# A change to a kernel

A Trainium2 kernel in Tile for eight cores. Each change is traced through the code before it is run; then its result is given, and at the end why.

## The inputs

From the reference program:

~~~python
kernel_name = 'mk_vit_tower_postln_d1_tok_img256_r4_409163'
~~~

The reference program's inputs, by name, type and shape, before any split over the cores:

~~~text
x: bfloat16 [8, 64, 128, 64]
L0_tok_W: bfloat16 [64, 1152]
L0_ffn_router_w: bfloat16 [8, 64]
L0_ffn_w1: bfloat16 [8, 64, 64]
L0_ffn_b1: bfloat16 [8, 64]
L0_ffn_w2: bfloat16 [8, 64, 64]
L0_ffn_b2: bfloat16 [8, 64]
~~~

## The kernel

This version passes the check below.

~~~python
import math
import numpy as np
import concourse.bass as bass
from concourse import mybir
F32 = mybir.dt.float32
BF = mybir.dt.bfloat16
AF = mybir.ActivationFunctionType
OP = mybir.AluOpType
AX = mybir.AxisListType
ALL = [list(range(8))]
C = 64
NT = 8
E = 8
OW = 65
VW = 66
NORM_FLOOR = 1e-24
LN_EPS = 1e-5
LN_SHIFT = 24
SYM = (1, 2, 3)
def input_shard_spec():
    return {"x": (("core_a", "core_b", "hbm"), None, None, None)}
def bc(ap, n):
    k = len(ap.shape)
    return ap.unsqueeze(k).to_broadcast([*ap.shape, n])
def dft_rows():
    import ml_dtypes
    p, f = np.arange(16), np.arange(9)
    ang = 2 * np.pi * np.outer(f, p) / 16
    d = np.concatenate([np.cos(ang), -np.sin(ang)]) / 4.0
    hi = d.astype(ml_dtypes.bfloat16)
    lo = (d - hi.astype(np.float64)).astype(ml_dtypes.bfloat16)
    rows = np.zeros((4, 32, 2, 16), ml_dtypes.bfloat16)
    rows[:, :18, 0], rows[:, :18, 1] = hi, lo
    return rows.reshape(128, 32)
def kernel(tc, ins, outs):
    nc = tc.nc
    x, W = ins["x"], ins["L0_tok_W"]
    rw, w1, b1, w2, b2 = (ins["L0_ffn_" + k] for k in ("router_w", "w1", "b1", "w2", "b2"))
    out = outs[0]
    dft = nc.inline_tensor(dft_rows(), name="dft_rows")
    pid = nc.partition_id()
    with (
        tc.tile_pool(name="const", bufs=1) as cp,
        tc.tile_pool(name="work", bufs=1) as wp,
        tc.tile_pool(name="e", bufs=4) as ep,
        tc.tile_pool(name="pss", bufs=2, space=bass.MemoryType.PSUM) as pss,
        tc.tile_pool(name="pso", bufs=1, space=bass.MemoryType.PSUM) as pso,
    ):
        nc.scalar.preload_act_table_set("natural_log_exp_and_others")
        wr = cp.tile([128, 16, C], BF, name="wr")
        wv = W[:, :].rearrange("(g d) (r c) -> g r d c", g=4, c=C)
        dsb = cp.tile([128, 2, 16], BF, name="dsb")
        nc.gpsimd.dma_start(out=dsb[:].rearrange("p a b -> p (a b)"), in_=dft[:, :])
        for g in range(4):
            eng = nc.sync if g % 2 == 0 else nc.scalar
            eng.dma_start(out=wr[32 * g : 32 * g + 18], in_=wv[g])
        xt = wp.tile([128, 72, C], BF, name="xt")
        for a, b in ((0, 24), (24, 48), (48, 72)):
            bb = min(b, 64)
            nc.sync.dma_start(out=xt[0:64, a:b, :], in_=x[0, :, a:b, :])
            nc.scalar.dma_start(out=xt[64:128, a:bb, :], in_=x[0, :, 64 + a : 64 + bb, :])
        w1d = cp.tile([128, E, C], BF, name="w1d")
        w1v = w1[:, :, :].rearrange("e d h -> d e h")
        w2p = cp.tile([128, 4, C], BF, name="w2p")
        b2s = cp.tile([8, C], BF, name="b2s")
        b1r = cp.tile([4, 128], BF, name="b1r")
        rwr = cp.tile([8, 2, C], BF, name="rwr")
        warm = cp.tile([128, 512], BF, name="warm")
        nc.vector.memset(warm[:], 0.0)
        shift = cp.tile([128, 1], F32, name="shift")
        nc.vector.memset(shift[:], 0.5 * LN_SHIFT * math.log(2.0))
        vm = wp.tile([128, NT, VW], BF, name="vm")
        nc.vector.memset(vm[:, :, C : C + 1], 5.0)
        idt = cp.tile([128, 128], BF, name="idt")
        nc.gpsimd.memset(idt[:], 0.0)
        nc.gpsimd.affine_select(
            out=idt[:], in_=idt[:], compare_op=OP.not_equal, fill=1.0, base=0, pattern=[[-1, 128]], channel_multiplier=1
        )
        send = wp.tile([128, 8, NT * OW], BF, name="send")
        nc.gpsimd.memset(send[:], 0.0)
        def rsqrt(dst, src):
            nc.scalar.activation(dst, src, AF.Ln, scale=float(2**LN_SHIFT))
            nc.scalar.activation(dst, dst, AF.Exp, scale=-0.5, bias=shift[:])
        wps = pso.tile([128, 512], F32, name="wps", tag="y1")
        for i in range(8):
            nc.tensor.matmul(wps[:], lhsT=warm[:, 0:128], rhs=warm[:], start=True, stop=True)
        weff = cp.tile([128, 16, C], BF, name="weff")
        psw = [pss.tile([128, 2, 512], F32, name="psw", tag="s") for _ in range(2)]
        for d in range(16):
            for part in range(2):
                for g in range(4):
                    rows = slice(32 * g, 32 * g + 18)
                    nc.tensor.matmul(
                        psw[g // 2][0:64, g % 2, d * 16 : d * 16 + 16],
                        lhsT=wr[rows, d, :],
                        rhs=dsb[rows, part, :],
                        start=(part == 0),
                        stop=(part == 1),
                    )
        for g2 in range(2):
            src = psw[g2][0:64, :, 0:256].rearrange("c g (d p) -> c p g d", p=16)
            for hf in range(2):
                dst = weff[64 * hf : 64 * hf + 64, :, 32 * g2 : 32 * g2 + 32].rearrange("c p (g d) -> c p g d", g=2)
                if hf == 0 and g2 == 0:
                    nc.vector.tensor_copy(dst, src)
                else:
                    nc.scalar.copy(dst, src)
        for _ in range(4):
            nc.tensor.matmul(wps[:], lhsT=warm[:, 0:128], rhs=warm[:], start=True, stop=True)
        xq = wp.tile([128, 8, 9, C], BF, name="xq")
        for m0, m1 in ((0, 3), (3, 6), (6, 9)):
            if m1 == 9:
                nc.vector.tensor_copy(xt[64:128, 64:72, :], xt[64:128, 63:64, :].to_broadcast([64, 8, C]))
            nc.vector.tensor_copy(
                xq[:, :, m0:m1, :], xt[:, 8 * m0 : 8 * m1, :].rearrange("c (m q) v -> c q m v", q=8)
            )
        h = wp.tile([128, NT, C], F32, name="h")
        f = wp.tile([128, NT, C], F32, name="f")
        ss = wp.tile([128, NT], F32, name="ss")
        rn = wp.tile([128, NT], F32, name="rn")
        mx = wp.tile([128, NT], F32, name="mx")
        negm = wp.tile([128, NT], F32, name="negm")
        em = wp.tile([128, NT], F32, name="em")
        sq = wp.tile([128, NT, C], F32, name="sq")
        vp = wp.tile([128, NT, OW], BF, name="vp")
        ftd = wp.tile([128, NT, 128], BF, name="ftd")
        mine = wp.tile([128, 4, 128], BF, name="mine")
        def ks(ap, hf):
            return ap.rearrange("p (a k) d -> p a k d", a=2)[:, :, 2 * hf : 2 * hf + 2]
        def ks2(ap, hf):
            return ap.rearrange("p (a k) -> p a k", a=2)[:, :, 2 * hf : 2 * hf + 2]
        def half_tiles(ap, hf):
            return ap.rearrange("p (a k) d -> p a k d", a=2)[:, :, 2 * hf : 2 * hf + 2]
        for hf in range(2):
            psh = pss.tile([128, 2, 8, C], F32, name="psh", tag="s")
            for kk in range(2):
                for p in range(16):
                    for th in range(2):
                        rows = slice(th * 64, th * 64 + 64)
                        m0 = 2 * (2 * hf + kk) + p // 8
                        nc.tensor.matmul(
                            psh[:, th, kk, :],
                            lhsT=xq[rows, p % 8, m0 : m0 + 2, :].rearrange("c m v -> c (m v)"),
                            rhs=weff[rows, p, :],
                            start=(p == 0),
                            stop=(p == 15),
                        )
            if hf == 1:
                for _ in range(7):
                    nc.tensor.matmul(wps[:], lhsT=warm[:, 0:128], rhs=warm[:], start=True, stop=True)
            hp = psh[:, :, 0:2, :]
            nc.scalar.activation(ks(sq[:], hf), hp, AF.Square)
            nc.vector.reduce_sum(out=ks2(ss[:], hf), in_=ks(sq[:], hf), axis=AX.X)
            nc.vector.tensor_scalar_max(ks2(ss[:], hf), ks2(ss[:], hf), NORM_FLOOR)
            rsqrt(ks2(rn[:], hf), ks2(ss[:], hf))
            nc.vector.tensor_mul(ks(vm[:, :, 0:C], hf), hp, bc(ks2(rn[:], hf), C))
            pst = pso.tile([128, 2, 2, 128], BF, name="pst", tag=("t", "ro")[hf])
            for th in range(2):
                for k in range(2):
                    for u in range(2):
                        nc.tensor.transpose(
                            pst[64 * u : 64 * u + 64, th, k, :], vm[:, 4 * th + 2 * hf + k, 0:C], idt[:]
                        )
            nc.vector.tensor_copy(half_tiles(ftd[:], hf), pst[:])
            nc.vector.tensor_mul(ks2(mx[:], hf), ks2(ss[:], hf), ks2(rn[:], hf))
            nc.vector.scalar_tensor_tensor(
                out=ks2(negm[:], hf), in0=ks2(mx[:], hf), scalar=-1.0, in1=ks2(rn[:], hf), op0=OP.mult, op1=OP.mult
            )
            nc.scalar.copy(ks(h[:], hf), hp)
        nc.vector.tensor_copy(mine[0:64], ftd[0:64, 0:4, :])
        nc.vector.tensor_copy(mine[64:128], ftd[64:128, 4:8, :])
        nc.scalar.activation(em[:], negm[:], AF.Exp, scale=-1.0)
        nc.gpsimd.tensor_copy(vm[:, :, C + 1 : C + 2], negm[:].unsqueeze(2))
        nc.gpsimd.tensor_mul(vp[:], vm[:, :, 0:OW], bc(em[:], OW))
        nc.gpsimd.tensor_mul(f[:], h[:], bc(rn[:], C))
        fall = wp.tile([128, 8, 512], BF, name="fall")
        vall = wp.tile([128, 8, NT * VW], BF, name="vall")
        with tc.collective(replica_groups=ALL, shared_outs=[fall[:], vall[:]], sems=2) as cc:
            cc.remote_dma_broadcast_einops(
                fall[:], mine[:].rearrange("p q t -> p (q t)"), remote_sem=cc.sems[0], repeat="R p f -> S p R f"
            )
            cc.remote_dma_broadcast_einops(
                vall[:], vm[:].rearrange("p t w -> p (t w)"), remote_sem=cc.sems[1], repeat="R p f -> S p R f"
            )
            cc.wait_inc(cc.sems[0], 16, acquire=[fall[:]])
            cc.wait_inc(cc.sems[1], 16, acquire=[vall[:]])
        nc.gpsimd.dma_start(out=w1d[0:64], in_=w1v)
        nc.gpsimd.dma_start(out=w1d[64:128], in_=w1v)
        nc.gpsimd.dma_start(out=w2p[:], in_=w2[:, :, :].rearrange("(k e) h d -> (e h) k d", e=2))
        nc.gpsimd.dma_start(out=b2s[:], in_=b2[:, :])
        nc.gpsimd.dma_start(out=b1r[:], in_=b1[:, :].rearrange("(k e) h -> k (e h)", e=2))
        nc.gpsimd.dma_start(out=rwr[:, 0, :], in_=rw[:, :])
        nc.gpsimd.dma_start(out=rwr[:, 1, :], in_=rw[:, :])
        frel = [wp.tile([128, 4, 128], BF, name=f"frel{d}") for d in SYM]
        vrel = [wp.tile([128, NT, VW], BF, name=f"vrel{d}") for d in (*SYM, 4)]
        f4 = wp.tile([128, NT, 128], BF, name="f4")
        for n, d in enumerate((*SYM, 4)):
            slot = bass.ds((pid + d) % 8, 1)
            if d == 4:
                for up in range(2):
                    for th in range(2):
                        nc.sync.dma_start(
                            out=f4[64 * up : 64 * up + 64, 4 * th : 4 * th + 4, :].rearrange("p q t -> p (q t)"),
                            in_=fall[64 * th : 64 * th + 64, slot, :].rearrange("p r f -> p (r f)"),
                        )
            else:
                nc.sync.dma_start(
                    out=frel[n][:].rearrange("p q t -> p (q t)"), in_=fall[:, slot, :].rearrange("p r f -> p (r f)")
                )
            nc.sync.dma_start(
                out=vrel[n][:].rearrange("p t w -> p (t w)"), in_=vall[:, slot, :].rearrange("p r f -> p (r f)")
            )
        negm4 = wp.tile([128, NT], F32, name="negm4")
        em4 = wp.tile([128, NT], F32, name="em4")
        vp4 = wp.tile([128, NT, OW], BF, name="vp4")
        oacc = wp.tile([128, NT, OW], F32, name="oacc")
        units = []
        for blk, d in enumerate((0, *SYM, 4)):
            for t in range(NT):
                units.append((blk, d, t))
        state = {}
        def qk(n):
            blk, d, t = units[n]
            sc = pss.tile([128, 1024], F32, name="sc", tag="s")
            stat = f4 if d == 4 else ftd
            mov = None if d in (0, 4) else frel[blk - 1]
            for u in range(2):
                rows = slice(64 * u, 64 * u + 64)
                nc.tensor.matmul(
                    sc[:, 512 * u : 512 * u + 512],
                    lhsT=stat[rows, t, :],
                    rhs=(ftd[rows, 4 * u : 4 * u + 4, :] if mov is None else mov[rows]).rearrange("p q t -> p (q t)"),
                    start=True,
                    stop=True,
                )
            e = ep.tile([128, NT, 128], BF, name="e")
            bias = (negm4 if d == 4 else negm)[:, t : t + 1]
            nc.scalar.activation(e[:].rearrange("p c t -> p (c t)"), sc[:], AF.Exp, bias=bias)
            state[n] = [e, None]
        yz = {}
        def columns(n):
            blk, d, t = units[n]
            if t == 0:
                yz[blk] = [pso.tile([128, 4, OW], F32, name=f"y{b}", tag=f"y{b}") for b in range(2)]
            e = state[n][0]
            vals = vp4 if d == 4 else vp
            for c in range(NT):
                b, o = divmod(c, 4)
                nc.tensor.matmul(
                    yz[blk][b][:, o, :],
                    lhsT=e[:, c, :],
                    rhs=vals[:, t, :],
                    start=(t == 0 and o == 0),
                    stop=(t == NT - 1),
                    skip_group_check=True,
                )
        def turn(n):
            e = state[n][0]
            tp = pso.tile([128, NT, 128], BF, name="tp", tag="t")
            for c in range(NT):
                nc.tensor.transpose(tp[:, c, :], e[:, c, :], idt[:])
            et = ep.tile([128, NT, 128], BF, name="et")
            nc.vector.tensor_copy(et[:], tp[:])
            state[n][1] = et
        def rows_(n):
            blk, d, t = units[n]
            et = state[n][1]
            ro = pso.tile([128, OW], F32, name="ro", tag="ro")
            for c in range(NT):
                nc.tensor.matmul(
                    ro[:], lhsT=et[:, c, :], rhs=vrel[blk - 1][:, c, 0:OW], start=(c == 0), stop=(c == NT - 1)
                )
            nc.vector.scalar_tensor_tensor(
                out=oacc[:, t, :], in0=ro[:], scalar=em[:, t : t + 1], in1=oacc[:, t, :], op0=OP.mult, op1=OP.add
            )
        def close(blk, d):
            for b in range(2):
                cols = slice(4 * b, 4 * b + 4)
                if d == 0:
                    nc.vector.tensor_copy(oacc[:, cols, :], yz[blk][b][:])
                elif d == 4:
                    nc.vector.tensor_add(out=oacc[:, cols, :], in0=yz[blk][b][:], in1=oacc[:, cols, :])
                else:
                    dst = send[:, bass.ds((pid + d) % 8, 1), b * 4 * OW : (b + 1) * 4 * OW]
                    nc.vector.tensor_copy(
                        dst.rearrange("p r w -> p (r w)"), yz[blk][b][:].rearrange("p o w -> p (o w)")
                    )
        def process(a, late):
            turn(a)
            if late is not None:
                rows_(late)
            columns(a)
            columns(a + 1)
            if a % 8 == 6:
                close(a // 8, units[a][1])
            turn(a + 1)
            rows_(a)
        got = wp.tile([128, 8, NT * OW], BF, name="got")
        n_sym = 8 * len(SYM)
        with tc.manual_schedule(engines={mybir.EngineType.PE, mybir.EngineType.Activation}):
            qk(0)
            qk(1)
            for n in range(8):
                columns(n)
                qk(n + 2)
            close(0, 0)
            late = None
            for a in range(8, 8 + n_sym, 2):
                if a > 8:
                    qk(a)
                    qk(a + 1)
                    process(a - 2, late)
                    late = a - 1
                if a == 16:
                    nc.vector.tensor_copy(negm4[:], vrel[3][:, :, C + 1])
                    nc.scalar.activation(em4[:], negm4[:], AF.Exp, scale=-1.0)
                    nc.vector.tensor_mul(vp4[:], vrel[3][:, :, 0:OW], bc(em4[:], OW))
            first4 = 8 + n_sym
            qk(first4)
            qk(first4 + 1)
            process(first4 - 2, late)
            rows_(first4 - 1)
            with tc.collective(replica_groups=ALL, shared_outs=[got[:]], sems=1) as cc:
                cc.remote_dma_broadcast_einops(got[:], send[:], remote_sem=cc.sems[0], rearrange="R p S f -> S p R f")
                cc.wait_inc(cc.sems[0], 16, acquire=[got[:]])
            for n in range(first4, len(units)):
                columns(n)
                if n + 2 < len(units):
                    qk(n + 2)
            rsum = wp.tile([128, NT * OW], F32, name="rsum")
            gs = [got[:, bass.ds((pid + 8 - d) % 8, 1), :].rearrange("p r w -> p (r w)") for d in SYM]
            nc.gpsimd.tensor_add(out=rsum[:], in0=gs[0], in1=gs[1])
            nc.gpsimd.tensor_add(out=rsum[:], in0=rsum[:], in1=gs[2])
            nc.vector.tensor_add(out=oacc[:], in0=oacc[:], in1=rsum[:].rearrange("p (t w) -> p t w", w=OW))
            close(4, 4)
        idx2 = cp.tile([128, 8], F32, name="idx2")
        res2 = cp.tile([128, C], BF, name="res2")
        nc.gpsimd.tensor_add(out=res2[:], in0=idt[:, 0:64], in1=idt[:, 64:128])
        nc.gpsimd.tensor_scalar(out=res2[:], in0=res2[:], scalar1=2.0, scalar2=1.0, op0=OP.mult, op1=OP.mult)
        sel = cp.tile([8, E, C], BF, name="sel")
        nc.gpsimd.tensor_copy(sel[:], bc(idt[0:8, 0:8], C))
        pt = pso.tile([128, 1024], BF, name="pt", tag="ro")
        nc.tensor.transpose(pt[:, 0:4], b1r[:], idt[0:4, 0:4])
        nc.tensor.transpose(pt[:, 4:12], rwr[:].rearrange("e r d -> e (r d)"), idt[0:8, 0:8])
        b1t = cp.tile([128, 4], F32, name="b1t")
        nc.vector.tensor_copy(b1t[:], pt[:, 0:4])
        rwt = cp.tile([128, 8], BF, name="rwt")
        nc.vector.tensor_copy(rwt[:], pt[:, 4:12])
        rden = wp.tile([128, NT], F32, name="rden")
        fcm = wp.tile([128, NT, C], F32, name="fcm")
        mean = wp.tile([128, NT], F32, name="mean")
        var = wp.tile([128, NT], F32, name="var")
        cen = wp.tile([128, NT, C], F32, name="cen")
        h1 = wp.tile([128, NT, C], F32, name="h1")
        hl = wp.tile([128, NT, 2, C], BF, name="hl")
        psx = pso.tile([128, NT, 128], BF, name="psx", tag="t")
        def layernorm_stats(src, s):
            nc.vector.reduce_sum(out=mean[:, s], in_=src, axis=AX.X)
            nc.vector.tensor_scalar_mul(mean[:, s], mean[:, s], 1.0 / C)
            nc.vector.tensor_sub(out=cen[:, s], in0=src, in1=bc(mean[:, s], C))
            nc.scalar.activation(sq[:, s], cen[:, s], AF.Square)
            nc.vector.reduce_sum(out=var[:, s], in_=sq[:, s], axis=AX.X)
            nc.vector.tensor_scalar(out=var[:, s], in0=var[:, s], scalar1=1.0 / C, scalar2=LN_EPS, op0=OP.mult, op1=OP.add)
            rsqrt(var[:, s], var[:, s])
        for b in range(2):
            s = slice(4 * b, 4 * b + 4)
            nc.vector.reciprocal(rden[:, s], oacc[:, s, C])
            nc.vector.tensor_mul(fcm[:, s], oacc[:, s, 0:C], bc(rden[:, s], C))
            nc.vector.scalar_tensor_tensor(
                out=fcm[:, s], in0=f[:, s], scalar=0.8, in1=fcm[:, s], op0=OP.mult, op1=OP.add
            )
            nc.scalar.activation(sq[:, s], fcm[:, s], AF.Square)
            nc.vector.reduce_sum(out=ss[:, s], in_=sq[:, s], axis=AX.X)
            nc.vector.tensor_scalar_max(ss[:, s], ss[:, s], NORM_FLOOR)
            rsqrt(rn[:, s], ss[:, s])
            nc.vector.tensor_mul(fcm[:, s], fcm[:, s], bc(rn[:, s], C))
            nc.vector.tensor_add(out=fcm[:, s], in0=fcm[:, s], in1=h[:, s])
            layernorm_stats(fcm[:, s], s)
            nc.vector.tensor_mul(h1[:, s], cen[:, s], bc(var[:, s], C))
            nc.vector.tensor_copy(hl[:, s, 0, :], h1[:, s])
            nc.vector.tensor_sub(out=hl[:, s, 1, :], in0=h1[:, s], in1=hl[:, s, 0, :])
            for t in range(4 * b, 4 * b + 4):
                nc.tensor.transpose(psx[:, t, :], hl[:, t].rearrange("p r d -> p (r d)"), idt[:])
        ht = wp.tile([128, NT * 128], BF, name="ht")
        nc.vector.tensor_copy(
            ht[:].rearrange("p (t a v) -> p t a v", a=2, v=C),
            psx[:].rearrange("p t w -> p (t w)").rearrange("p (a t v) -> p t a v", a=2, v=C),
        )
        psl = pso.tile([128, NT, E], F32, name="psl", tag="ro")
        for t in range(NT):
            nc.tensor.matmul(psl[:, t, :], lhsT=ht[:, t * 128 : t * 128 + 128], rhs=rwt[:], start=True, stop=True)
        lg = wp.tile([128, NT, E], F32, name="lg")
        nc.vector.tensor_copy(lg[:], psl[:])
        top = wp.tile([128, NT, 8], F32, name="top")
        for t in range(NT):
            nc.vector.max(out=top[:, t, :], in_=lg[:, t, :])
        pr = wp.tile([128, NT, E], F32, name="pr")
        den = wp.tile([128, NT, E], F32, name="den")
        nc.vector.tensor_sub(out=pr[:], in0=lg[:], in1=top[:, :, 0:1].to_broadcast([128, NT, E]))
        nc.scalar.activation(pr[:], pr[:], AF.Tanh, scale=0.5)
        keep = wp.tile([128, NT, E], F32, name="keep")
        nc.vector.tensor_tensor(out=keep[:], in0=lg[:], in1=top[:, :, 1:2].to_broadcast([128, NT, E]), op=OP.is_ge)
        nc.vector.tensor_scalar(out=den[:], in0=pr[:], scalar1=-1.0, scalar2=1.0, op0=OP.mult, op1=OP.add)
        nc.vector.reciprocal(den[:], den[:])
        nc.vector.scalar_tensor_tensor(out=pr[:], in0=pr[:], scalar=1.0, in1=den[:], op0=OP.add, op1=OP.mult)
        tot = wp.tile([128, NT], F32, name="tot")
        nc.vector.reduce_sum(out=tot[:], in_=pr[:], axis=AX.X)
        nc.vector.tensor_mul(keep[:], keep[:], pr[:])
        two = wp.tile([128, NT], F32, name="two")
        nc.vector.reduce_sum(out=two[:], in_=keep[:], axis=AX.X)
        nc.vector.scalar_tensor_tensor(out=two[:], in0=tot[:], scalar=1e-12, in1=two[:], op0=OP.mult, op1=OP.max)
        nc.vector.reciprocal(two[:], two[:])
        comb = wp.tile([128, NT, E], BF, name="comb")
        nc.vector.tensor_mul(comb[:], keep[:], bc(two[:], E))
        psc = pso.tile([8, NT, 128], BF, name="psc", tag="t")
        for t in range(NT):
            nc.tensor.transpose(psc[:, t, :], comb[:, t, :], idt[:])
        ct = wp.tile([8, NT * 128], BF, name="ct")
        nc.vector.tensor_copy(ct[:], psc[:].rearrange("p t w -> p (t w)"))
        g = wp.tile([128, 4, 1024], BF, name="g")
        for k in range(4):
            psg = pss.tile([128, 1024], F32, name="psg", tag="s")
            for hf in range(2):
                cols = slice(hf * 512, hf * 512 + 512)
                nc.tensor.matmul(
                    psg[:, cols],
                    lhsT=w1d[:, 2 * k : 2 * k + 2, :].rearrange("d e h -> d (e h)"),
                    rhs=ht[:, cols],
                    start=True,
                    stop=True,
                )
            nc.scalar.activation(g[:, k, :], psg[:], AF.Gelu, bias=b1t[:, k : k + 1])
        g2 = wp.tile([128, 4, 1024], BF, name="g2")
        for hf in range(2):
            cols = slice(hf * 512, hf * 512 + 512)
            for k in range(4):
                psb = pso.tile([128, 512], F32, name="psb", tag=f"y{k % 2}")
                nc.tensor.matmul(
                    psb[:],
                    lhsT=sel[:, 2 * k : 2 * k + 2, :].rearrange("d e h -> d (e h)"),
                    rhs=ct[:, cols],
                    start=True,
                    stop=True,
                )
                nc.vector.tensor_mul(g2[:, k, cols], g[:, k, cols], psb[:])
        zo = wp.tile([128, 2, 4 * C], BF, name="zo")
        full = [wp.tile([128, 8, 4 * C], BF, name=f"full{b}") for b in range(2)]
        ov = out[:, :, :].rearrange("b (v a t) d -> a v b (t d)", v=64, a=2)
        for b in range(2):
            s = slice(4 * b, 4 * b + 4)
            psy = pso.tile([128, 4, C], F32, name="psy", tag=("ro", "t")[b])
            for o in range(4):
                t = 4 * b + o
                cols = slice(t * 128, t * 128 + 128)
                nc.tensor.matmul(psy[:, o, :], lhsT=ht[:, cols], rhs=res2[:], start=True, stop=False)
                nc.tensor.matmul(psy[:, o, :], lhsT=ct[:, cols], rhs=b2s[:], start=False, stop=False)
                for k in range(4):
                    nc.tensor.matmul(psy[:, o, :], lhsT=g2[:, k, cols], rhs=w2p[:, k, :], start=False, stop=(k == 3))
            layernorm_stats(psy[:], s)
            nc.vector.tensor_mul(zo[:, b].rearrange("p (t d) -> p t d", d=C), cen[:, s], bc(var[:, s], C))
        with tc.collective(replica_groups=ALL, shared_outs=[full[0][:], full[1][:]], sems=2) as cc:
            for b in range(2):
                cc.remote_dma_broadcast_einops(full[b][:], zo[:, b], remote_sem=cc.sems[b], repeat="R p f -> S p R f")
            for b in range(2):
                cc.wait_inc(cc.sems[b], 16, acquire=[full[b][:]])
        for b in range(2):
            for a in range(2):
                eng = nc.sync if a == 0 else nc.scalar
                eng.dma_start(
                    out=ov[a][:, :, b * 256 : b * 256 + 256], in_=full[b][a * 64 : a * 64 + 64]
                )
~~~

## The check

Each version is built for the chip and then run in the instruction-level simulator with its race detector on. The run must end, and the outputs must be finite and agree with the reference within bounds. A version can fail by a data race, a semaphore race, a deadlock, NaN or inf, wrong values, a read of memory that it has not written, or a refusal by the build. The simulator fills memory that was never written with NaN and refuses most reads of bytes that still belong to an earlier tile. Tile gives a tile its slot at its first write; tiles of one tag take their slots in the order in which the code first writes them, while other ready work may be reordered; a deadlock over slots is found when the kernel is built.

## Change 1, to the kernel above

~~~diff
--- before.py
+++ after.py
@@ -81,39 +81,6 @@
         def rsqrt(dst, src):
             nc.scalar.activation(dst, src, AF.Ln, scale=float(2**LN_SHIFT))
             nc.scalar.activation(dst, dst, AF.Exp, scale=-0.5, bias=shift[:])
-        wps = pso.tile([128, 512], F32, name="wps", tag="y1")
-        for i in range(8):
-            nc.tensor.matmul(wps[:], lhsT=warm[:, 0:128], rhs=warm[:], start=True, stop=True)
-        weff = cp.tile([128, 16, C], BF, name="weff")
-        psw = [pss.tile([128, 2, 512], F32, name="psw", tag="s") for _ in range(2)]
-        for d in range(16):
-            for part in range(2):
-                for g in range(4):
-                    rows = slice(32 * g, 32 * g + 18)
-                    nc.tensor.matmul(
-                        psw[g // 2][0:64, g % 2, d * 16 : d * 16 + 16],
-                        lhsT=wr[rows, d, :],
-                        rhs=dsb[rows, part, :],
-                        start=(part == 0),
-                        stop=(part == 1),
-                    )
-        for g2 in range(2):
-            src = psw[g2][0:64, :, 0:256].rearrange("c g (d p) -> c p g d", p=16)
-            for hf in range(2):
-                dst = weff[64 * hf : 64 * hf + 64, :, 32 * g2 : 32 * g2 + 32].rearrange("c p (g d) -> c p g d", g=2)
-                if hf == 0 and g2 == 0:
-                    nc.vector.tensor_copy(dst, src)
-                else:
-                    nc.scalar.copy(dst, src)
-        for _ in range(4):
-            nc.tensor.matmul(wps[:], lhsT=warm[:, 0:128], rhs=warm[:], start=True, stop=True)
-        xq = wp.tile([128, 8, 9, C], BF, name="xq")
-        for m0, m1 in ((0, 3), (3, 6), (6, 9)):
-            if m1 == 9:
-                nc.vector.tensor_copy(xt[64:128, 64:72, :], xt[64:128, 63:64, :].to_broadcast([64, 8, C]))
-            nc.vector.tensor_copy(
-                xq[:, :, m0:m1, :], xt[:, 8 * m0 : 8 * m1, :].rearrange("c (m q) v -> c q m v", q=8)
-            )
         h = wp.tile([128, NT, C], F32, name="h")
         f = wp.tile([128, NT, C], F32, name="f")
         ss = wp.tile([128, NT], F32, name="ss")
@@ -125,13 +92,46 @@
         vp = wp.tile([128, NT, OW], BF, name="vp")
         ftd = wp.tile([128, NT, 128], BF, name="ftd")
         mine = wp.tile([128, 4, 128], BF, name="mine")
+        wps = pso.tile([128, 512], F32, name="wps", tag="y1")
         def ks(ap, hf):
             return ap.rearrange("p (a k) d -> p a k d", a=2)[:, :, 2 * hf : 2 * hf + 2]
         def ks2(ap, hf):
             return ap.rearrange("p (a k) -> p a k", a=2)[:, :, 2 * hf : 2 * hf + 2]
-        def half_tiles(ap, hf):
-            return ap.rearrange("p (a k) d -> p a k d", a=2)[:, :, 2 * hf : 2 * hf + 2]
-        for hf in range(2):
+        def keep_warm(n):
+            for _ in range(n):
+                nc.tensor.matmul(wps[:], lhsT=warm[:, 0:128], rhs=warm[:], start=True, stop=True)
+        weff = cp.tile([128, 16, C], BF, name="weff")
+        xq = wp.tile([128, 8, 9, C], BF, name="xq")
+        def fold():
+            psw = [pss.tile([128, 2, 512], F32, name="psw", tag="s") for _ in range(2)]
+            for d in range(16):
+                for part in range(2):
+                    for g in range(4):
+                        rows = slice(32 * g, 32 * g + 18)
+                        nc.tensor.matmul(
+                            psw[g // 2][0:64, g % 2, d * 16 : d * 16 + 16],
+                            lhsT=wr[rows, d, :],
+                            rhs=dsb[rows, part, :],
+                            start=(part == 0),
+                            stop=(part == 1),
+                        )
+            for g2 in range(2):
+                src = psw[g2][0:64, :, 0:256].rearrange("c g (d p) -> c p g d", p=16)
+                for hf in range(2):
+                    dst = weff[64 * hf : 64 * hf + 64, :, 32 * g2 : 32 * g2 + 32].rearrange(
+                        "c p (g d) -> c p g d", g=2
+                    )
+                    if hf == 0 and g2 == 0:
+                        nc.vector.tensor_copy(dst, src)
+                    else:
+                        nc.scalar.copy(dst, src)
+        def regroup(m0, m1):
+            if m1 == 9:
+                nc.vector.tensor_copy(xt[64:128, 64:72, :], xt[64:128, 63:64, :].to_broadcast([64, 8, C]))
+            nc.vector.tensor_copy(
+                xq[:, :, m0:m1, :], xt[:, 8 * m0 : 8 * m1, :].rearrange("c (m q) v -> c q m v", q=8)
+            )
+        def embed(hf):
             psh = pss.tile([128, 2, 8, C], F32, name="psh", tag="s")
             for kk in range(2):
                 for p in range(16):
@@ -145,15 +145,16 @@
                             start=(p == 0),
                             stop=(p == 15),
                         )
-            if hf == 1:
-                for _ in range(7):
-                    nc.tensor.matmul(wps[:], lhsT=warm[:, 0:128], rhs=warm[:], start=True, stop=True)
-            hp = psh[:, :, 0:2, :]
+            return psh[:, :, 0:2, :]
+        def square(hf, hp):
             nc.scalar.activation(ks(sq[:], hf), hp, AF.Square)
             nc.vector.reduce_sum(out=ks2(ss[:], hf), in_=ks(sq[:], hf), axis=AX.X)
             nc.vector.tensor_scalar_max(ks2(ss[:], hf), ks2(ss[:], hf), NORM_FLOOR)
             rsqrt(ks2(rn[:], hf), ks2(ss[:], hf))
+        def normalize(hf, hp):
             nc.vector.tensor_mul(ks(vm[:, :, 0:C], hf), hp, bc(ks2(rn[:], hf), C))
+            nc.scalar.copy(ks(h[:], hf), hp)
+        def flip(hf):
             pst = pso.tile([128, 2, 2, 128], BF, name="pst", tag=("t", "ro")[hf])
             for th in range(2):
                 for k in range(2):
@@ -161,17 +162,37 @@
                         nc.tensor.transpose(
                             pst[64 * u : 64 * u + 64, th, k, :], vm[:, 4 * th + 2 * hf + k, 0:C], idt[:]
                         )
-            nc.vector.tensor_copy(half_tiles(ftd[:], hf), pst[:])
-            nc.vector.tensor_mul(ks2(mx[:], hf), ks2(ss[:], hf), ks2(rn[:], hf))
+            nc.vector.tensor_copy(
+                ftd[:].rearrange("p (a k) d -> p a k d", a=2)[:, :, 2 * hf : 2 * hf + 2], pst[:]
+            )
+        with tc.manual_schedule(
+            engines={mybir.EngineType.PE, mybir.EngineType.Activation, mybir.EngineType.DVE}
+        ):
+            keep_warm(8)
+            fold()
+            regroup(0, 3)
+            regroup(3, 6)
+            keep_warm(4)
+            hp0 = embed(0)
+            square(0, hp0)
+            regroup(6, 9)
+            hp1 = embed(1)
+            normalize(0, hp0)
+            square(1, hp1)
+            flip(0)
+            keep_warm(4)
+            normalize(1, hp1)
+            flip(1)
+            keep_warm(2)
+            nc.vector.tensor_copy(mine[0:64], ftd[0:64, 0:4, :])
+            nc.vector.tensor_copy(mine[64:128], ftd[64:128, 4:8, :])
+            nc.vector.tensor_mul(mx[:], ss[:], rn[:])
             nc.vector.scalar_tensor_tensor(
-                out=ks2(negm[:], hf), in0=ks2(mx[:], hf), scalar=-1.0, in1=ks2(rn[:], hf), op0=OP.mult, op1=OP.mult
-            )
-            nc.scalar.copy(ks(h[:], hf), hp)
-        nc.vector.tensor_copy(mine[0:64], ftd[0:64, 0:4, :])
-        nc.vector.tensor_copy(mine[64:128], ftd[64:128, 4:8, :])
-        nc.scalar.activation(em[:], negm[:], AF.Exp, scale=-1.0)
-        nc.gpsimd.tensor_copy(vm[:, :, C + 1 : C + 2], negm[:].unsqueeze(2))
-        nc.gpsimd.tensor_mul(vp[:], vm[:, :, 0:OW], bc(em[:], OW))
+                out=negm[:], in0=mx[:], scalar=-1.0, in1=rn[:], op0=OP.mult, op1=OP.mult
+            )
+            nc.vector.tensor_copy(vm[:, :, C + 1 : C + 2], negm[:].unsqueeze(2))
+            nc.scalar.activation(em[:], negm[:], AF.Exp, scale=-1.0)
+            nc.vector.tensor_mul(vp[:], vm[:, :, 0:OW], bc(em[:], OW))
         nc.gpsimd.tensor_mul(f[:], h[:], bc(rn[:], C))
         fall = wp.tile([128, 8, 512], BF, name="fall")
         vall = wp.tile([128, 8, NT * VW], BF, name="vall")
~~~

### Trace

1. The hunks, in order.
 - Hunk 1 removes the top-level `wps` allocation, its 8 and 4 matmuls, the `psw` fold, the `weff` copies and the `xq` loop.
 - Hunk 2 allocates `wps` (tag "y1"), `weff` and `xq` later. It drops `half_tiles` and defines `keep_warm`, `fold`, `regroup` and `embed`.
 - Hunk 3 splits the old `hf` loop into `square`, `normalize` and `flip`, and moves the 7 warm matmuls out.
 - Hunk 4 adds `tc.manual_schedule` over PE, Activation and DVE with a fixed call order. `mx` and `negm` become full-width, and the `vm` column C+1 write and the `vp` product move from gpsimd to vector.

2. Names. `wps` is used only by `keep_warm` now. `half_tiles` has no later use, and `flip` spells out the same rearrange. `psw`, `src`, `dst`, `rows` and `hp` become locals; `close` defines its own `dst`, and `qk` its own `rows`. Nothing dangles.

3. Tag "s" slots (two, each 2 x 512 x 4 = 4 KiB, two banks). First writes in code order are `psw[0]` (g=0), `psw[1]` (g=2), `psh` of `embed(0)`, `psh` of `embed(1)`, then `sc`. Both `psh` tiles now live together: can that starve a slot? `psh`0 needs `psw[0]` freed by one vector copy and one scalar copy; `psh`1 needs `psw[1]` freed by two scalar copies. All four copies are in `fold()`, ahead of both embeds, and they wait only on fold matmuls and on copies before them. The next claimant is `qk(0)`, after every reader of `psh`0 has been issued. Two tiles, two slots: no third is asked for in between.

4. Other PSUM tags. `wps` holds "y1" until `keep_warm(2)`; `columns(0)` is the next user, in a later block. `pst` takes "t" for hf=0 and "ro" for hf=1, each freed by one vector copy. `tp` and `ro` follow in code order. The total is still 4 + 4 = 8 banks.

5. Fixed orders: is there a cycle among the three queues?
 - PE: warm 8, fold, warm 4, embed 0, embed 1, flip 0, warm 4, flip 1, warm 2.
 - DVE: one fold copy, regroup 0-3, regroup 3-6, sum and max of half 0, regroup 6-9, `vm` product 0, sum and max of half 1, `ftd` copy 0, `vm` product 1, `ftd` copy 1, `mine`, `mx`, `negm`, `vm` column, `vp`.
 - Activation: three fold copies, Square 0, Ln, Exp, `h` copy 0, Square 1, Ln, Exp, `h` copy 1, `em`.
 
 Embed 1 waits for regroup 6-9, which stands behind the sum of half 0, which waits on Square 0 and embed 0: all earlier. `vm` product 0 waits on Exp 0, which waits only on max 0. The sum of half 1 waits on Square 1, behind `h` copy 0. If `h` copy 0 waits for `vm` product 0 (same PSUM banks), that product is ahead of the sum on DVE. Flip 0 waits on `vm` product 0. `ftd` copy 0 waits on flip 0, which is behind embed 1, and embed 1 needs nothing on DVE later than regroup 6-9. `vp` waits on `em`, which waits on `negm`, earlier on DVE. Every edge points backwards in one global code order, so no cycle forms.

6. `xq` coverage. For hf=0, `m0 = 2 * (2 * hf + kk) + p // 8` is 0 at the first trip and 3 at kk=1, p=15; the slice reaches m=4. Regroups (0,3) and (3,6) cover 0..5. For hf=1, `m0` runs 4..7 and reaches m=8, and regroup (6,9) precedes `embed(1)`. Its upper rows 64..71 of `xt` are not loaded by DMA (`bb = min(b, 64)`), but the broadcast copy from row 63 writes them just before the regroup reads them. For partitions 0..63 the DMA loads 48..72. No unwritten byte is read.

7. Accumulation groups. In `fold`, g picks its own bank, and each (g, d) group runs part 0 then part 1 with no other start in that bank between. In `embed`, each `th` row of `psh` is 8 x 64 x 4 = 2 KiB, one bank, and kk=0 finishes before kk=1 starts there. A later start clears written-bits of finished columns but, by the Trainium skill's PSUM page, leaves their data. The two row halves `th` write different banks, as do the four row groups of `fold`.

8. Same-bank access by two engines. `normalize` has the vector product and the scalar copy read one `psh`, and `fold` has vector and scalar reading `psw[0]`. The PSUM page makes even read against read a collision. Tile's bank tracker serializes same-bank accesses of two engines within a tensor; step 5 showed that the resulting waits fit the fixed order. While PE fills `psh`1, Activation and DVE read `psh`0 in the other slot's banks. Closed.

9. Full-width `mx` and `negm`. `nc.vector.tensor_mul(mx[:], ss[:], rn[:])` needs all 8 columns. `ks2` for hf=0 writes columns 0,1,4,5, and for hf=1 columns 2,3,6,7. Both calls to `square` come first. Columns 0..7 are complete, so nothing is NaN; the values equal the former halves.

10. The `vm` column. Who writes each column? C gets 5.0 by the early memset, 0..63 come from `normalize`, and 65 now from `nc.vector.tensor_copy`, fp32 into bf16 in SBUF. The writer is before the `cc.remote_dma_broadcast_einops` that sends `vm`, and Tile tracks that access. `vp` reads `vm[:, :, 0:OW]`, columns 0..64, and `em` broadcast over 65. VectorE accepts both SBUF operands, and both start at partition 0. The Trainium skill's VectorE page warns that program order alone does not make a same-engine read after write safe; Tile generates the semaphores for such edges, `negm` to the column copy included, and manual scheduling fixes order while the context still traces dependencies.

11. `flip` and `mine`. `vm[:, 4 * th + 2 * hf + k, 0:C]` is [128, 64], transposed to 64 partitions at 64u, as before. For hf=0 the tiles are 0,1,4,5; for hf=1 they are 2,3,6,7. `mine` takes tiles 0..3 and 4..7 after `flip(1)`. The remaining gpsimd product `f` reads `h` and `rn`, complete after `normalize(1)`; `rn` is next rewritten only near the end, with a tracked dependency.

12. Forecast. The change fixes an order and shifts two operations to VectorE. The riskiest access is `embed(1)` claiming the second "s" slot while `hp0` is still unread; it is closed by the `fold()` copies that free `psw[1]` ahead of it, with only two `psh` tiles alive. The three queues follow one acyclic order, and operands and coverage hold. A pass is expected.

Verdict before the run: it passes the check (chance of passing: 91 in 100).

### Result

The version passed the check.

## Why change 1 passed

A near version read memory that it had not written, or went out of bounds:

~~~text
concourse.bass_interp.WorkerFailure: Worker process crashed during simulation: 1 (exit code 1), 2 (exit code 1), 3 (exit code 1), 4 (exit code 1), 5 (exit code 1), 6 (exit code 1), 7 (exit code 1), 8 (exit code 1)
Worker 1 raised RuntimeError: Attempt to read data for sbuf tensor xq_162 (id: 31) accessed memory that's partially uninitialized
(The other workers' errors are in this exception's `raised`, and on stderr.)
~~~

From that version to this one:

~~~diff
--- before.py
+++ after.py
@@ -172,7 +172,7 @@
             fold()
             regroup(0, 3)
+            regroup(3, 6)
             keep_warm(4)
             hp0 = embed(0)
-            regroup(3, 6)
             square(0, hp0)
             regroup(6, 9)
~~~

The tightest place is `xq` and the order in which `regroup` fills it. `embed(0)` reads `m0 : m0 + 2` with `m0 = 2 * (2 * hf + kk) + p // 8`, so `m0` runs 0 to 3 and the slices cover m = 0 to 4. `regroup(0, 3)` writes m = 0, 1, 2; only `regroup(3, 6)` supplies m = 3 and 4, and it now stands before `hp0 = embed(0)`. `regroup(6, 9)` stands before `embed(1)`, which reads m = 4 to 8.

The near version placed `regroup(3, 6)` after `hp0 = embed(0)`. Its message names `xq_162`, "partially uninitialized". The message does not name the instruction; the differing lines make it likely the first matmul of `embed(0)` whose slice reaches m = 3: kk=0 with p // 8 = 0 reads 0 and 1, kk=0 with p // 8 = 1 reads 1 and 2, and kk=1 starts at `m0` = 2 and reads 2 and 3.

The rule comes from the check and the message: memory must be written before it is read. Tile derives a dependency from accesses already traced, so a write traced after the read does not feed it. In the kernel before the change, the whole `xq` loop stood ahead of both passes.

The trace in hindsight. The forecast was right. Step 6 decided it: it ran `m0` for both halves and matched the slices to the regroups, 0 to 4 against 0 to 5, which is exactly what the near version breaks. The closing step instead called the second "s" slot claimed by `embed(1)` the riskiest access; that is a ranking, and the slot count in step 3 holds. The result settles the doubts about a cycle among the three fixed queues and about slots. Step 8 rests on Tile's bank tracker as described; the chip is not run. No conclusion that the forecast rests on is false, but at least one wording is: in step 1 the 7 warm matmuls are not moved but replaced by `keep_warm(4)` and `keep_warm(2)`.

To carry over. When a fill loop is split into calls interleaved with their readers, compute the index range each reader touches, including the overlap such as `m0 + 2`, and check that the calls placed before it cover that range.
